# Rescheduling the last third of the adaLN / BitFFN kernel: hidden-tile quantisation, late FFN products and transposes move across PE, DVE and ACT

A Trainium2 kernel in raw Bass, reviewed for correctness before it was run.

## The reference

~~~python
import numpy as np
import jax
import jax.numpy as jnp
def _softmax(x, axis=-1):
    return jax.nn.softmax(x, axis=axis)
def _gelu(x):
    return jax.nn.gelu(x, approximate=True)
def _silu(x):
    return jax.nn.silu(x)
def _sigmoid(x):
    return jax.nn.sigmoid(x)
def _layernorm(x, axis=-1, eps=1e-05):
    m = jnp.mean(x, axis=axis, keepdims=True)
    v = jnp.var(x, axis=axis, keepdims=True)
    return (x - m) / jnp.sqrt(v + eps)
def _scatter_add(tgt, idx, src, axis=0):
    return tgt.at[idx].add(src)
def _segment_sum(src, seg, n):
    return jax.ops.segment_sum(src, seg, n)
kernel_name = 'mk_adaln_ffn_d1_seqx_r8_5de5d0'
def setup_inputs(seed: int=0):
    np.random.seed(seed)
    _w = jnp.asarray
    def _rec_inputs():
        import jax
        import jax.numpy as jnp
        _rk = jax.random.key(seed)
        x = 7.22e-05 + 1 * jax.random.normal(jax.random.fold_in(_rk, 1), (32, 32, 256), jnp.float32)
        _lenS = 32 - jax.random.randint(jax.random.fold_in(_rk, 7), (32,), 0, max(1, 32 // 4) + 1, jnp.int32)
        _lenS2 = 32 - jax.random.randint(jax.random.fold_in(_rk, 8), (32,), 0, max(1, 32 // 4) + 1, jnp.int32)
        cond_2048 = 0.0061147 + 1.02565 * jax.random.normal(jax.random.fold_in(_rk, 11), (32, 256), jnp.float32)
        return (x, cond_2048)
    x, cond_2048 = _rec_inputs()
    def _L0_cond_setup():
        import jax, jax.numpy as jnp
        import numpy as np
        DIM = 256
        H = 16
        DH = 128
        INNER = H * DH
        MLP = 4 * DIM
        B, T = (2, 256)
        EPS = 1e-06
        def _ln(x):
            mu = jnp.mean(x, axis=-1, keepdims=True)
            var = jnp.var(x, axis=-1, keepdims=True)
            return (x - mu) * jax.lax.rsqrt(var + EPS)
        key = jax.random.key(seed)
        ks = jax.random.split(key, 12)
        s = 0.02
        return {'x': jax.random.normal(ks[0], (B, T, DIM), jnp.float32), 'timestep_embed': jax.random.normal(ks[1], (B, DIM), jnp.float32), 'ada_w': jax.random.normal(ks[2], (DIM, 6 * DIM), jnp.float32) * s, 'ada_b': jnp.zeros((6 * DIM,), jnp.float32), 'qkv_w': jax.random.normal(ks[3], (DIM, 3 * INNER), jnp.float32) * s, 'qkv_b': jnp.zeros((3 * INNER,), jnp.float32), 'out_w': jax.random.normal(ks[4], (INNER, DIM), jnp.float32) * s, 'out_b': jnp.zeros((DIM,), jnp.float32), 'ffn_w1': jax.random.normal(ks[5], (DIM, MLP), jnp.float32) * s, 'ffn_b1': jnp.zeros((MLP,), jnp.float32), 'ffn_w2': jax.random.normal(ks[6], (MLP, DIM), jnp.float32) * s, 'ffn_b2': jnp.zeros((DIM,), jnp.float32)}
    _L0_cond_all = _L0_cond_setup()
    _L0_cond_in = {k: v for k, v in _L0_cond_all.items() if k in ('ada_w', 'ada_b', 'qkv_w', 'qkv_b', 'out_w', 'out_b', 'ffn_w1', 'ffn_b1', 'ffn_w2', 'ffn_b2')}
    del _L0_cond_all
    def _L0_ffn_setup():
        import jax, jax.numpy as jnp
        import numpy as np
        EPS = 1e-08
        def _rmsnorm(x, g):
            return g * (x * jax.lax.rsqrt(jnp.mean(x * x, axis=-1, keepdims=True) + EPS))
        def _act_quant(x):
            scale = 127.0 / jnp.clip(jnp.max(jnp.abs(x), axis=-1, keepdims=True), 0.0001, None)
            y = jnp.clip(jnp.round(x * scale), -128, 127) / scale
            return x + jax.lax.stop_gradient(y - x)
        def _ternary_quant(w):
            s = jnp.mean(jnp.abs(w))
            wq = jnp.round(jnp.tanh(w / (s + EPS))) * jnp.arctanh(s)
            return w + jax.lax.stop_gradient(wq - w)
        def _linear_bit(x, w, g):
            xq = _act_quant(_rmsnorm(x, g))
            wq = _ternary_quant(w)
            return jnp.einsum('bsd,od->bso', xq, wq)
        key = jax.random.key(seed)
        k = jax.random.split(key, 4)
        B, S, D, H = (4, 256, 256, 1024)
        std_up = float(np.sqrt(2.0 / (D + H)))
        std_dn = float(np.sqrt(2.0 / (H + D)))
        return {'x': jax.random.normal(k[0], (B, S, D), dtype=jnp.float32), 'w1': jax.random.normal(k[1], (H, D), dtype=jnp.float32) * std_up, 'g1': jnp.ones((D,), dtype=jnp.float32), 'w2': jax.random.normal(k[2], (H, D), dtype=jnp.float32) * std_up, 'g2': jnp.ones((D,), dtype=jnp.float32), 'w3': jax.random.normal(k[3], (D, H), dtype=jnp.float32) * std_dn, 'g3': jnp.ones((H,), dtype=jnp.float32)}
    _L0_ffn_all = _L0_ffn_setup()
    _L0_ffn_in = {k: v for k, v in _L0_ffn_all.items() if k in ('w1', 'g1', 'w2', 'g2', 'w3', 'g3')}
    del _L0_ffn_all
    return {'x': x, 'cond_2048': cond_2048, 'L0_cond_ada_w': _L0_cond_in['ada_w'], 'L0_cond_ada_b': _L0_cond_in['ada_b'], 'L0_cond_qkv_w': _L0_cond_in['qkv_w'], 'L0_cond_qkv_b': _L0_cond_in['qkv_b'], 'L0_cond_out_w': _L0_cond_in['out_w'], 'L0_cond_out_b': _L0_cond_in['out_b'], 'L0_cond_ffn_w1': _L0_cond_in['ffn_w1'], 'L0_cond_ffn_b1': _L0_cond_in['ffn_b1'], 'L0_cond_ffn_w2': _L0_cond_in['ffn_w2'], 'L0_cond_ffn_b2': _L0_cond_in['ffn_b2'], 'L0_ffn_w1': _L0_ffn_in['w1'], 'L0_ffn_g1': _L0_ffn_in['g1'], 'L0_ffn_w2': _L0_ffn_in['w2'], 'L0_ffn_g2': _L0_ffn_in['g2'], 'L0_ffn_w3': _L0_ffn_in['w3'], 'L0_ffn_g3': _L0_ffn_in['g3']}
def reference(x, cond_2048, L0_cond_ada_w, L0_cond_ada_b, L0_cond_qkv_w, L0_cond_qkv_b, L0_cond_out_w, L0_cond_out_b, L0_cond_ffn_w1, L0_cond_ffn_b1, L0_cond_ffn_w2, L0_cond_ffn_b2, L0_ffn_w1, L0_ffn_g1, L0_ffn_w2, L0_ffn_g2, L0_ffn_w3, L0_ffn_g3):
    import jax
    import jax.numpy as jnp
    def _L0_cond_ref(x, timestep_embed, ada_w, ada_b, qkv_w, qkv_b, out_w, out_b, ffn_w1, ffn_b1, ffn_w2, ffn_b2):
        import jax, jax.numpy as jnp
        import numpy as np
        DIM = 256
        H = 16
        DH = 128
        INNER = H * DH
        MLP = 4 * DIM
        B, T = (2, 256)
        EPS = 1e-06
        def _ln(x):
            mu = jnp.mean(x, axis=-1, keepdims=True)
            var = jnp.var(x, axis=-1, keepdims=True)
            return (x - mu) * jax.lax.rsqrt(var + EPS)
        Bc, Tc, D = x.shape
        ada = (timestep_embed @ ada_w + ada_b)[:, None, :]
        shift1, scale1, gate1, shift2, scale2, gate2 = jnp.split(ada, 6, axis=-1)
        x1 = _ln(x) * (1.0 + scale1) + shift1
        qkv = (x1 @ qkv_w + qkv_b).reshape(Bc, Tc, 3, H, DH)
        q, k, v = (qkv[:, :, 0], qkv[:, :, 1], qkv[:, :, 2])
        scale = DH ** (-0.5)
        attn = jnp.einsum('bthd,bshd->bhts', q, k) * scale
        attn = jax.nn.softmax(attn, axis=-1)
        attn_out = jnp.einsum('bhts,bshd->bthd', attn, v).reshape(Bc, Tc, INNER)
        attn_out = attn_out @ out_w + out_b
        x = x + gate1 * attn_out
        x2 = _ln(x) * (1.0 + scale2) + shift2
        h = jax.nn.gelu(x2 @ ffn_w1 + ffn_b1, approximate=False)
        x = x + gate2 * (h @ ffn_w2 + ffn_b2)
        return x
    def _L0_ffn_ref(x, w1, g1, w2, g2, w3, g3):
        import jax, jax.numpy as jnp
        import numpy as np
        EPS = 1e-08
        def _rmsnorm(x, g):
            return g * (x * jax.lax.rsqrt(jnp.mean(x * x, axis=-1, keepdims=True) + EPS))
        def _act_quant(x):
            scale = 127.0 / jnp.clip(jnp.max(jnp.abs(x), axis=-1, keepdims=True), 0.0001, None)
            y = jnp.clip(jnp.round(x * scale), -128, 127) / scale
            return x + jax.lax.stop_gradient(y - x)
        def _ternary_quant(w):
            s = jnp.mean(jnp.abs(w))
            wq = jnp.round(jnp.tanh(w / (s + EPS))) * jnp.arctanh(s)
            return w + jax.lax.stop_gradient(wq - w)
        def _linear_bit(x, w, g):
            xq = _act_quant(_rmsnorm(x, g))
            wq = _ternary_quant(w)
            return jnp.einsum('bsd,od->bso', xq, wq)
        swish = jax.nn.silu(_linear_bit(x, w1, g1))
        x_v = _linear_bit(x, w2, g2)
        h = swish * x_v
        return _linear_bit(h, w3, g3)
    x = x + _L0_ffn_ref(_L0_cond_ref(x, cond_2048, L0_cond_ada_w, L0_cond_ada_b, L0_cond_qkv_w, L0_cond_qkv_b, L0_cond_out_w, L0_cond_out_b, L0_cond_ffn_w1, L0_cond_ffn_b1, L0_cond_ffn_w2, L0_cond_ffn_b2), L0_ffn_w1, L0_ffn_g1, L0_ffn_w2, L0_ffn_g2, L0_ffn_w3, L0_ffn_g3)
    return x
_drawn_inputs = setup_inputs
def setup_inputs(seed=0):
    import zlib
    import numpy as np
    out = dict(_drawn_inputs(seed))
    spreads = {'L0_cond_ada_b': (0.0, 0.1),
     'L0_cond_qkv_b': (0.0, 0.1),
     'L0_cond_out_b': (0.0, 0.1),
     'L0_cond_ffn_b1': (0.0, 0.31),
     'L0_cond_ffn_b2': (0.0, 0.1),
     'L0_ffn_g1': (1.0, 0.2),
     'L0_ffn_g2': (1.0, 0.2),
     'L0_ffn_g3': (1.0, 0.2)}
    factors = {}
    for name, (base, spread) in spreads.items():
        noise = np.random.default_rng([zlib.crc32(name.encode()), seed]).standard_normal(out[name].shape)
        drawn = base * np.exp(spread * noise) if base else spread * noise
        out[name] = jnp.asarray(drawn.astype(out[name].dtype))
    for name, factor in factors.items():
        out[name] = (out[name] * factor).astype(out[name].dtype)
    return out
~~~

## The kernel before

This version passed the check below.

Parts that the change does not touch are left out, as marked.

~~~python
from contextlib import ExitStack
import concourse.bass as bass
from concourse import mybir
F32 = mybir.dt.float32
F32R = mybir.dt.float32r
BF16 = mybir.dt.bfloat16
F16 = mybir.dt.float16
FP8 = mybir.dt.float8e4
ALU = mybir.AluOpType
ACT = mybir.ActivationFunctionType
AX = mybir.AxisListType
P = 128
LN_EPS = 1e-6
RMS_EPS = 1e-8
QUANT_FLOOR = 1e-4
QUANT_CAP = 127.0 / QUANT_FLOOR
ROWS = 1.5 * 2.0 ** 10
ROUND = 1.5 * 2.0 ** 23 + 0x6600
ATANH_HALF = 0.5493061443340549
TERN_ORDER = (2, 0, 1)
SIZE = {F32: 4, F32R: 4, BF16: 2, F16: 2, FP8: 1}
class Count:
# ... lines 23 to 42 left out
def adaln_bitffn(nc, x, cond, ada_w, ada_b, qkv_w, qkv_b, out_w, out_b, ffn_w1, ffn_b1, ffn_w2, ffn_b2,
                 w1, g1, w2, g2, w3, g3, out):
    NB, TB, D = x.shape
    T = NB * TB
    NT = T // P
    KD = D // P
    INNER = out_w.shape[0]
    DH = P
    H = INNER // DH
    HG = 4
    NG = H // HG
    GC = HG * DH
    MLP = ffn_w1.shape[1]
    MT = MLP // P
    BPT = P // TB
    SM_SCALE = float(DH) ** -0.5
    QT = 2 * P
    NQ = T // QT
    QB = QT // TB
    NPROJ = HG + 2
    ADA_COPIES = 4
    HALVES = 2
    HW = GC // HALVES
    MC = MLP // 2
    HALF = 2 * NQ
    NU = 2 * HALF
    assert NG == 4 and NQ == 4 and KD == 2
    TERN_UNITS = (3, 5, 6)
# ... lines 71 to 83 left out
    gate_rows_d = nc.dram_tensor("gate_rows_scratch", (NB, 2 * D), F32, kind="Internal").ap()
# ... lines 85 to 87 left out
    with ExitStack() as ctx:
        floor = Floor(nc)
        sb, at = floor.new, floor.at
        def sem(name):
            return ctx.enter_context(nc.semaphore(name))
# ... lines 93 to 96 left out
        NBIAS = 6 * KD + 3 * H + MT
# ... lines 98 to 104 left out
        CH = 2 * KD * HW
        VW = KD * GC
        SLOT = HALVES * CH
        WO = SLOT + VW
# ... lines 109 to 210 left out
        proj_banks, att_banks, wide_banks = [ctx.enter_context(nc.psum_tensor(name, [P, 2, 512], F32))
                                             for name in ("proj_banks", "att_banks", "wide_banks")]
        proj_bank, att_bank, wide_bank = [[pair[:, i, :] for i in range(2)] for pair in (proj_banks, att_banks, wide_banks)]
        out_bank, turn_bank = [ctx.enter_context(nc.psum_tensor(name, [P, 512], F32)) for name in ("out_bank", "turn_bank")]
# ... lines 215 to 225 left out
        END_Z = [(b, t, c) for b in (NQ - 2, NQ - 1) for t in range(2) for c in range(2)]
# ... lines 227 to 489 left out
        def _(pe):
            def three_pass(dst, pairs, start=True, stop=True, late=None, each=None):
# ... lines 492 to 502 left out
                return mm
            def qk_unit(u, h, late=None):
                g, Q, c, r = group(u), quarter(u), h // (HG // HALVES), h % (HG // HALVES)
                hi, lo = w_hi[g % 2], w_lo[g % 2]
# ... lines 507 to 535 left out
            def first_qk_unit(u):
                Q = quarter(u)
# ... lines 538 to 561 left out
            def attend(u):
# ... lines 563 to 570 left out
                elif u == NU - 1:
                    pe.wait_ge(shifted, NU)
                    pe.wait_ge(v_kept, 2 * NU)
                elif u > HALF:
                    a = (u - HALF) // 2 - 2
# ... lines 576 to 634 left out
            def tern_total(p):
# ... lines 636 to 639 left out
                else:
                    pe.wait_ge(abs_read, p)
                pe.matmul(turn_bank[:, i:i + 1], ones[:, :], abs_sum[:, i:i + 1], start=True, stop=True).then_inc(abs_total, 1)
            def tern_turn(p):
                pe.wait_ge(tern_ready, p + 1)
# ... lines 645 to 655 left out
            def x2_turn(b):
                pe.wait_ge(xn2_ready, 2 * b + 2)
                if b >= 1:
                    pe.wait_ge(q_kept, 2 * b)
                for k in range(KD):
                    for j in range(2):
# ... lines 662 to 664 left out
            def end_x2_turn(b, t):
                pe.wait_ge(xn2_ready, 2 * b + t + 1)
                pe.wait_ge(at_lo_made, 2 * NU)
                for k in range(KD):
                    mm = pe.transpose(att_bank[t][:, k * P:(k + 1) * P], xn2[:, t, k * P:(k + 1) * P], ident[:, :])
# ... lines 670 to 689 left out
            def ffn2(b, t):
                if t == 0:
                    pe.wait_ge(f2_lo_made, 2)
                    pe.wait_ge(x2_scaled, b + 1)
                    if b >= 1:
                        pe.wait_ge(hq_kept, 2 * b if b == NQ - 2 else 2 * b - 1)
                tok = slice(t * P, (t + 1) * P)
                lows = ((h_lo_made, (MT // 2) * (b + 1) - 2), (h_lo_dve, 2)) if b == NQ - 2 else (
                    (h_lo_made, (MT // 2) * (b + 1)),)
                three_pass(turn_bank[:, t * D:(t + 1) * D],
                           [(h_hi[:, m, tok], h_lo[:, m, tok], f2_hi[:, m, :], f2_lo[:, m, :])
                            for m in range(MT)],
                           late=("lhsT", *lows) if t == 0 else None,
                           each=(h_hi_made, (MT // 2) * b) if t == 0 else None).then_inc(ffn2_mm, 1)
            def late_ffn2(b, t, j):
                if j == 0 and t == 0:
                    pe.wait_ge(at_lo_made, 2 * NU)
                pe.wait_ge(h_hi_made, (MT // 2) * b + j + 1)
                low = (h_lo_made, (MT // 2) * b + j + 1) if j < 2 else (h_lo_dve, j - 1)
                tok = slice(t * P, (t + 1) * P)
                last = j == MT // 2 - 1
                mm = three_pass(proj_bank[0][:, t * D:(t + 1) * D],
                                [(h_hi[:, m, tok], h_lo[:, m, tok], f2_hi[:, m, :], f2_lo[:, m, :])
                                 for m in (2 * j, 2 * j + 1)], start=(j == 0 and t == 0), stop=last and t == 1,
                                late=("lhsT", low))
                if last:
                    mm.then_inc(ffn2_mm, 1)
            def end_ffn2(b, j):
                last = MT // 2 - 1
                if j == 0:
                    pe.wait_ge(out_read, NQ)
                pe.wait_ge(h_hi_made, (MT // 2) * b + j + 1)
                for t in range(2):
                    tok = slice(t * P, (t + 1) * P)
                    mm = three_pass(out_bank[:, t * D:(t + 1) * D],
                                    [(h_hi[:, m, tok], h_lo[:, m, tok], f2_hi[:, m, :], f2_lo[:, m, :])
                                     for m in (2 * j, 2 * j + 1)], start=(j == 0 and t == 0),
                                    stop=(j == last and t == 1),
                                    late=("lhsT", (h_lo_dve, 2 + j + 1)) if t == 0 else None)
                    if j == last:
                        mm.then_inc(ffn2_mm, 1)
            def q_turn(b, t, bank=turn_bank, xg=xg, alone=False, free=False):
                if alone:
                    pe.wait_ge(q_rounded_act, 2)
                else:
                    pe.wait_ge(q_rounded, 2 * (2 * b + t + 1))
                pe.wait_ge(ffn2_read, b + 1)
                if b == NQ - 2 and t == 0:
                    pe.wait_ge(hq_kept, 2 * b)
                if t == 1 and free:
                    pe.wait_ge(gelu_done, MT * (NQ - 1))
                elif alone:
                    pe.wait_ge(mid_scaled, 2)
                elif t == 1 and not alone:
                    pe.wait_ge(q_kept, 2 * b + 1)
                dst = bank[:, t * D:(t + 1) * D].bitcast(F16)
                for i in range(2):
                    for k in range(KD):
                        mm = pe.transpose(dst[:, (i * KD + k) * P:(i * KD + k + 1) * P],
                                          rounded(xg[:, t, i, k * P:(k + 1) * P]), ident_h[:, :])
                mm.then_inc(q_turned, 1)
            def z_product(b, t, c, banks=wide_bank, held=None):
                if c == 0:
                    pe.wait_ge(q_kept, 2 * b + t + 1)
                if b < NQ - 2 and 2 * t + c > 0:
                    held = 4 * b + 2 * t + c
                for i in range(2):
                    if held is not None:
                        pe.wait_ge((silu_done, h_ready)[i], held)
                    for k in range(KD):
                        mm = pe.matmul(banks[i][:, :], qt_bf[:, b, t, i * KD + k, :], w12t[:, i, k, c * MC:(c + 1) * MC],
                                       start=(k == 0), stop=(k == KD - 1))
                mm.then_inc(z_mm, 1)
            def end_z(i):
# ... lines 764 to 766 left out
                if not earlier:
                    if end_z_banks[i] is wide_bank:
                        pe.wait_ge(gelu_done, MT * (NQ - 1))
                    elif end_z_banks[i] is att_bank:
                        pe.wait_ge(gelu_done, MT * NQ)
                    else:
                        pe.wait_ge(ffn2_read, NQ - 1)
                z_product(b, t, c, end_z_banks[i], held)
            def hq_turn(b, t, rows, bank=turn_bank):
                pe.wait_ge(hq_rounded, 2 * b + t + 1)
                if t == 0:
                    pe.wait_ge(x2_scaled, b + 2)
                    pe.wait_ge(q_kept, 2 * b + 2)
                elif bank is turn_bank:
                    pe.wait_ge(hq_kept, 2 * b + 1)
                else:
                    pe.wait_ge(at_lo_made, 2 * (HALF + 2 * b + 5))
# ... lines 784 to 787 left out
            def last_product(b, t, dst, cols, rows):
                pe.wait_ge(hq_kept, 2 * b + t + 1)
                for m in range(MT):
                    mm = pe.matmul(dst[:, cols], rows[:, m, :], w3t[:, m, :], start=(m == 0), stop=(m == MT - 1))
                mm.then_inc(last_mm, 1)
            def last_of_pair(a, b, t):
                pe.wait_ge(gelu_done, MT * b + 6)
                last_product(a, t, wide_bank[0], slice(t * D, (t + 1) * D), hqt_bf[a][t])
            def keep_running(n, bank=att_bank[1], of=ident[:, :]):
                for i in range(n):
                    pe.matmul(bank[:, 0:P], of, of, start=True, stop=True)
# ... lines 799 to 808 left out
            pe.wait_ge(bias_in, 48)
            pe.transpose(att_bank[0][:, 0:NBIAS], bias_rows, ident[0:NBIAS, 0:NBIAS]).then_inc(turned0, 1)
            x_turn(0)
            ada_cols(out_bank, 0, ada1_in, range(KD), ADA_COPIES)
            keep_running(5, of=filler)
            opening_qk()
            for u in range(HALF):
                if u > 0 and u % 2 == 0:
                    first_qk_unit(u)
                elif u > 0:
                    qk_unit(u, 0)
                if u > 0:
                    qk_unit(u, 1)
                if u in (2, 4):
                    x_turn(u // 2 + 1)
                qk_unit(u, 2)
                if u >= 1:
                    attend(u - 1)
                qk_unit(u, HG - 1)
                v_unit(u, 0)
                v_unit(u, 1)
                if u == 0:
                    ada_cols(side, 3 * D, [ada2_in, ada2_in], range(2 * KD))
                if u in (2, 4, 5):
                    tern_total((2, 4, 5).index(u))
                score(u)
                if u == 0:
                    x_turn(1)
                    gates()
                else:
                    for t in range(2):
                        out_proj(u - 1, t)
                if u in TERN_UNITS:
                    tern_turn(TERN_UNITS.index(u))
            for q in range(NQ):
                u, b, a = HALF + 2 * q, q - 1, q - 2
                qk_unit(u, 0)
                qk_unit(u, 1)
                attend(u - 1)
                qk_unit(u, 2)
                qk_unit(u, 3)
                v_unit(u, 0)
                if a >= 0:
                    q_turn(a, 0)
                v_unit(u, 1)
                if a < 0:
                    score(u)
                out_proj(u - 1, 0)
                if a >= 0:
                    pe.wait_ge(at_lo_made, 2 * u)
                    z_product(a, 0, 0)
                    q_turn(a, 1)
                    score(u)
                out_proj(u - 1, 1)
                if a >= 0:
                    z_product(a, 0, 1)
                u = u + 1
                qk_unit(u, 0)
                if a >= 0:
                    z_product(a, 1, 0)
                qk_unit(u, 1)
                if a >= 0:
                    z_product(a, 1, 1)
                qk_unit(u, 2)
                if b >= 0:
                    x2_turn(b)
                qk_unit(u, 3)
                v_unit(u, 0)
                attend(u - 1)
                v_unit(u, 1)
                score(u)
                out_proj(u - 1, 0)
                if u < NU - 1:
                    if b >= 0:
                        pe.wait_ge(at_lo_made, 2 * u)
                        ffn1(b, range(MT // 2))
                    out_proj(u - 1, 1)
                    if b >= 0:
                        ffn1(b, [MT // 2])
                    if a >= 0:
                        hq_turn(a, 0, h_tiles[0])
                    if b >= 0:
                        ffn1(b, range(MT // 2 + 1, MT))
                    if a >= 0:
                        last_of_pair(a, b, 0)
                        hq_turn(a, 1, h_tiles[1], att_bank[0])
                    if b >= 0:
                        ffn2(b, 0)
                    if a >= 0:
                        last_of_pair(a, b, 1)
                    if b >= 0:
                        ffn2(b, 1)
            a, b = NQ - 2, NQ - 1
            out_proj(NU - 2, 1)
            pe.wait_ge(at_lo_made, 2 * (NU - 1))
            ffn1(a, range(0, 2))
            attend(NU - 1)
            ffn1(a, range(2, 5))
            for t in range(2):
                out_proj(NU - 1, t)
            ffn1(a, range(5, 6))
            hq_turn(a - 1, 0, h_tiles[0])
            ffn1(a, range(6, MT))
            for j in range(3):
                late_ffn2(a, 0, j)
            hq_turn(a - 1, 1, h_tiles[1])
            for t in range(2):
                end_x2_turn(b, t)
            for j in range(3):
                late_ffn2(a, 1, j)
            for t in range(2):
                late_ffn2(a, t, 3)
            ffn1(b, range(MT), end_ffn1_bank, True)
            end_ffn2(b, 0)
            q_turn(a, 0, turn_bank, late_xg)
            end_ffn2(b, 1)
            q_turn(a, 1, wide_bank[1], late_xg, free=True)
            end_z(0)
            end_z(1)
            end_ffn2(b, 2)
            end_ffn2(b, 3)
            end_z(2)
            end_z(3)
            for t in range(2):
                last_product(a - 1, t, turn_bank, slice(t * D, (t + 1) * D), hqt_bf[a - 1][t])
            pe.wait_ge(xc_ready, NQ)
            pe.wait_ge(h_ready, 4 * a + 2)
            keep_running(8)
            q_turn(b, 0, out_bank)
            q_turn(b, 1, turn_bank, alone=True)
            end_z(4)
            end_z(5)
            end_z(6)
            end_z(7)
            for n in (2, 3, 4):
                keep_running(4, turn_bank)
                pe.wait_ge(h_ready, 4 * b + n)
            half_cols = (hqt_bf[b][0], late_hqt[1])
            def end_last(t):
                pe.wait_ge(h_ready, 4 * b + 4)
                last_product(a, t, end_last_bank[0][t], slice(0, D), (late_hqt[0], hqt_bf[a][0])[t])
            def end_hq_turn(t, bank):
                pe.wait_ge(late_rounded, t + 1)
                pe.wait_ge(h_ready, 4 * b + 2)
# ... lines 953 to 956 left out
            def half_turn(t, i):
                pe.wait_ge(hq_rounded, 2 * (NQ - 2) + 2 * t + i + 1)
                pe.wait_ge(q_kept, 2 * NQ)
                pe.wait_ge(h_ready, 4 * b + 4)
                for m in range(MT // 2):
# ... lines 962 to 965 left out
            def half_product(t, i):
                if t == 1 and i == 1:
                    pe.wait_ge(half_kept_dve, 1)
                else:
                    pe.wait_ge(half_kept, 2 * t + i + 1)
                if i == 0:
                    pe.wait_ge(hq_kept, 2 * b)
                for m in range(i * MT // 2, (i + 1) * MT // 2):
                    mm = pe.matmul(end_last_bank[1][t][:, 0:D], half_cols[t][:, m, :], w3t[:, m, :],
# ... lines 975 to 991 left out
        def _(dve):
            own = Count(startup_steps)
            steps = Count(ffn_steps)
            def after(n):
                dve.wait_ge(startup_steps, n)
            def ffn_after(n):
                dve.wait_ge(ffn_steps, n)
            dve.memset(filler, 1.0).then_inc(filler_made, 1)
# ... lines 1000 to 1076 left out
            def tern_thresholds(p):
                i = TERN_ORDER[p]
                mean = abs_mean[:, i:i + 1]
                dve.wait_ge(abs_total, p + 1)
                dve.tensor_scalar(mean, turn_bank[:, i:i + 1], 1.0 / (MLP * D), None, ALU.mult).then_inc(abs_read, 1)
                dve.wait_ge(abs_read, p + 1)
                for j, sign in enumerate((ATANH_HALF, -ATANH_HALF)):
# ... lines 1084 to 1094 left out
            def tern_ratio():
# ... lines 1096 to 1101 left out
                dve.tensor_tensor(ratio[:, :, 0], ratio[:, :, 0], ratio[:, :, 1], ALU.mult).then_inc(ratio_ready, 1)
            def keep_v(u, t):
                dve.wait_ge(projected, NPROJ * u + HG + t + 1)
                dve.wait_ge(bv_in[u % 2], 16 * (1 + u // HALF))
# ... lines 1106 to 1110 left out
            def softmax_shift(u):
# ... lines 1112 to 1117 left out
                dve.tensor_tensor(scores[:, :, :], src, row_max[:, :].unsqueeze(2).broadcast_to([P, 2 * HG, TB]),
                                  ALU.subtract).then_inc(shifted, 1)
            def softmax_norm(u):
                sc = scores[:, :, :]
                dve.wait_ge(exp_done, u + 1)
# ... lines 1123 to 1129 left out
                dve.transpose(probs_t[:, :, :], sc).then_inc(probs_turned, 1)
            def at_turn(u, p):
                dve.wait_ge(attended, 2 * u + 2)
                dve.transpose(att_from(u, p), attended_rows(u, p)).then_inc(at_turned, 1)
            def at_low(u, p):
                dve.wait_ge(at_hi_made, 2 * u + p + 1)
                dve.tensor_tensor(att_to(at_lo, p), att_from(u, p), att_to(at_hi, p).bitcast(F32),
# ... lines 1137 to 1158 left out
            def residual_stats(b, xa=xa):
                dve.wait_ge(res_done, b + 1)
                stats = [steps.up(dve.bn_stats(bn2[:, t, :], xa[:, t, :])) for t in range(2)]
                for t in range(2):
                    ffn_after(stats[t])
                    dve.bn_aggr(mv2[:, t, :], bn2[:, t, :]).then_inc(var2_ready, 1)
            def x2_norm(b, xa=xa):
                dve.wait_ge(rstd2_ready, b + 1)
                for t in range(2):
# ... lines 1168 to 1180 left out
            def end_x2_scale(b):
# ... lines 1182 to 1193 left out
                for t in range(2):
                    x2_low(b, b + t + 1, late_x2, slice(t * P, (t + 1) * P))
            def ffn_residual(b, bank=turn_bank, xa=xa, gate=gate2):
                dve.wait_ge(bias_made, b + 1)
                dve.wait_ge(ffn2_mm, 2 * b + 2)
# ... lines 1199 to 1258 left out
            def last_add(b):
                dve.wait_ge(ffn2_read, b + 1)
                dve.tensor_tensor(late_xa[:, :, :], late_xa[:, :, :], gb, ALU.add).then_inc(xc_ready, 1)
            def last_weigh(b):
                dve.wait_ge(xc_ready, b + 1)
# ... lines 1264 to 1293 left out
            def end_hidden(i, h):
# ... lines 1295 to 1297 left out
                dve.scalar_tensor_tensor(h[t][:, c * MC:(c + 1) * MC], end_z_banks[i][1][:, :], deq[:, b % 2, t, 1:2],
                                         late_swish[:, i % 4, :], ALU.mult, ALU.mult).then_inc(h_ready, 1)
            def inverse_of(b, t, maximum):
                ffn_after(maximum)
                return steps.up(dve.reciprocal(hqrec[:, b % 2, t:t + 1], hamax[:, b % 2, t:t + 1]))
            def scale_of(b, t, inverse):
                dve.wait_ge(hrms_ready, 2 * b + t + 1)
                ffn_after(inverse)
                dve.tensor_scalar(hqscale[:, b % 2, t:t + 1], hqrec[:, b % 2, t:t + 1], 127.0, hrms[:, b % 2, t:t + 1],
                                  ALU.mult, ALU.min).then_inc(hq_scaled, 1)
            def hidden(b, t, c, banks=wide_bank, h=h_tiles):
                cols = slice(c * MC, (c + 1) * MC)
                dve.wait_ge(deq_made, 2 * b + t + 1)
# ... lines 1311 to 1313 left out
            def weigh(h, g, dst):
                return steps.up(dve.tensor_tensor(dst, h, g, ALU.mult))
            def hidden_max(b, t, h):
                return steps.up(dve.tensor_reduce(hamax[:, b % 2, t:t + 1], h, AX.X, ALU.max, apply_absolute_value=True))
            def hidden_scales(b, t, maximum):
                ffn_after(maximum)
                n = steps.up(dve.reciprocal(hqrec[:, b % 2, t:t + 1], hamax[:, b % 2, t:t + 1]))
# ... lines 1321 to 1323 left out
            def hidden_deq(b, t):
# ... lines 1325 to 1327 left out
                dve.tensor_scalar(hdeq[:, b % 2, t:t + 1], hqmax[:, b % 2, t:t + 1], 0.5 / 127.0 / QUANT_CAP, alpha[:, 2:3], ALU.mult,
                                  ALU.mult).then_inc(hdeq_made, 1)
            def hidden_weigh(b, t):
                dve.wait_ge(hsq_ready, 2 * b + t + 1)
                return weigh(h_tiles[t], g3_row[:, :], h_tiles[t])
            def hidden_round(b, t, maximum):
                ffn_after(steps.up(hidden_scales(b, t, maximum)))
                dve.tensor_scalar(h_tiles[t], h_tiles[t], hqscale[:, b % 2, t:t + 1], ROUND, ALU.mult, ALU.add).then_inc(hq_rounded, 1)
                hidden_deq(b, t)
            def output(b, t, src):
# ... lines 1338 to 1396 left out
            for q in range(NQ):
                u, b, a = HALF + 2 * q, q - 1, q - 2
                if a >= 0:
                    ffn_residual(a)
                    dve.wait_ge(g_scaled, 2)
                    weighed = [quantise_weigh(a, t) for t in range(2)]
                for p in range(2):
                    at_turn(u - 1, p)
                if a >= 0:
                    ffn_after(weighed[0])
                    quantise_round(a, 0, quantise_amax(0))
                    ffn_after(weighed[1])
                    maxima = quantise_amax(1)
                if q == 0:
                    split_v(3)
                if a < 0:
                    keep_v(u, 0)
                for p in range(2):
                    at_low(u - 1, p)
                if a >= 0:
                    quantise_round(a, 1, maxima)
                    for t in range(2):
                        quantise_deq(a, t)
                    keep_v(u, 0)
                keep_v(u, 1)
                if a >= 0:
                    hidden(a, 0, 0)
                softmax_shift(u)
                if b >= 0:
                    residual(b)
                if a >= 0:
                    hidden(a, 0, 1)
                if b >= 0:
                    residual_stats(b)
                if a >= 0:
                    hidden(a, 1, 0)
                u = u + 1
                if b >= 0:
                    x2_norm(b)
                if a >= 0:
                    hidden(a, 1, 1)
                softmax_norm(u - 1)
                if b >= 0:
                    x2_scale(b)
                if a >= 0:
                    weighed = hidden_weigh(a, 0)
                if b >= 0:
                    x2_low(b, b + 1)
                for p in range(2):
                    at_turn(u - 1, p)
                keep_v(u, 0)
                for p in range(2):
                    at_low(u - 1, p)
                keep_v(u, 1)
                softmax_shift(u)
                if u == NU - 1:
                    softmax_norm(u)
                if a >= 0:
                    ffn_after(weighed)
                    maximum = hidden_max(a, 0, h_tiles[0])
                if u == NU - 1:
                    for p in range(2):
                        at_turn(u, p)
                else:
                    softmax_norm(u)
                if a >= 0:
                    hidden_round(a, 0, maximum)
                if u == NU - 1:
                    for p in range(2):
                        at_low(u, p)
                if a >= 0:
                    weighed = hidden_weigh(a, 1)
                    ffn_after(weighed)
                    hidden_round(a, 1, hidden_max(a, 1, h_tiles[1]))
                    if u < NU - 1:
                        outputs(a)
            a, b = NQ - 2, NQ - 1
            def h_low(b, j):
                m = slice(2 * j, 2 * j + 2)
                dve.wait_ge(h_hi_made, (MT // 2) * b + j + 1)
                dve.tensor_tensor(h_lo[:, m, :], hf(2 * j, 2), h_hi[:, m, :].bitcast(F32), ALU.subtract).then_inc(h_lo_dve, 1)
            residual(b, late_xa)
            residual_stats(b, late_xa)
            h_low(a, 2)
            x2_norm(b, late_xa)
            h_low(a, 3)
            end_x2_scale(b)
            ffn_residual(a, proj_bank[0])
            end_quantise(a, xa, late_xg[:, :, :, :], lambda: h_low(b, 0), lambda: h_low(b, 1))
            for j in range(2, MT // 2):
                h_low(b, j)
            half = [slice(i * MC, (i + 1) * MC) for i in range(2)]
            def scale_last(t, inverse):
                dve.wait_ge(hrms_ready, 2 * b + t + 1)
                ffn_after(inverse)
                dve.tensor_scalar(hqscale[:, b % 2, t:t + 1], hqrec[:, b % 2, t:t + 1], 127.0, hrms[:, b % 2, t:t + 1],
                                  ALU.mult, ALU.min).then_inc(hq_scaled, 1)
            def round_last(t):
                dve.wait_ge(hq_scaled, 2 + t + 1)
                for i in range(2):
                    dve.tensor_scalar(late_weighted[:, t, half[i]], late_weighted[:, t, half[i]], hqscale[:, b % 2, t:t + 1],
                                      ROUND, ALU.mult, ALU.add).then_inc(hq_rounded, 1)
            end_hidden(0, late_h)
            end_hidden(1, late_h)
            last_gate(b)
            last_add(b)
            weighed = last_weigh(b)
            maxima = last_amax(weighed)
            inverse = last_inverse(maxima)
            last_scale(b, inverse)
            last_round(b)
            product = last_product(b)
            last_deq(b, product)
            end_hidden(2, late_h)
            end_hidden(3, late_h)
            dve.wait_ge(h_weighted, 2)
            maximum0 = hidden_max(a, 0, late_hw[0])
            inverse0 = inverse_of(a, 0, maximum0)
            scale_of(a, 0, inverse0)
            end_hidden(4, h_tiles)
            end_hidden(5, h_tiles)
            dve.wait_ge(h_weighted, 4)
            maximum1 = hidden_max(a, 1, late_hw[1])
            end_hidden(6, h_tiles)
            end_hidden(7, h_tiles)
            inverse1 = inverse_of(a, 1, maximum1)
            scale_of(a, 1, inverse1)
            dve.wait_ge(h_ready, 4 * b + 4)
            weighed = weigh(h_tiles[1][:, half[1]], g3_row[:, half[1]], late_weighted[:, 1, half[1]])
            dve.wait_ge(h_weighted, 6)
            last_maximum0 = hidden_max(b, 0, late_weighted[:, 0, :])
            last_inverse0 = inverse_of(b, 0, last_maximum0)
            scale_last(0, last_inverse0)
# ... lines 1530 to 1547 left out
        def _(act):
# ... lines 1549 to 1638 left out
            def scale_rows():
# ... lines 1640 to 1642 left out
                act.activation(g3_row[:, :], g3_row[:, :], ACT.Copy, scale=QUANT_CAP).then_inc(g_scaled, 1)
            def keep_q(b, t, bank=turn_bank):
                act.wait_ge(q_turned, 2 * b + t + 1)
                act.activation(qt_bf[:, b, t, :, :], bank[:, t * D:(t + 1) * D].bitcast(F16).rearrange(
                    "p (j t) -> p j t", j=2 * KD), ACT.Copy, bias=-ROWS).then_inc(q_kept, 1)
            def silu(b, t, c, banks=wide_bank):
                n = 4 * b + 2 * t + c
# ... lines 1650 to 1664 left out
            def square_hidden(b, t, h=None, others=None):
# ... lines 1666 to 1669 left out
                if b > 1:
                    act.wait_ge(hms_ready, 2 * (b - 2) + t + 1)
                act.activation(dump, (h or h_tiles)[t], ACT.Square, accum_out=hsq_sum[:, b % 2, t:t + 1]).then_inc(hsq_ready, 1)
            def keep_hq(b, t, dst, bank=turn_bank):
                act.wait_ge(hq_turned, 2 * b + t + 1)
                act.activation(dst, bank[:, :].bitcast(F16).rearrange("p (m t) -> p m t", m=MT), ACT.Copy,
                               bias=-ROWS).then_inc(hq_kept, 1)
            act.wait_ge(ident_made, 2)
            load_table(ACT.Exp)
            act.wait_ge(turned0, 1)
            act.copy(cond_t[:, :, :].rearrange("p k b -> p (k b)"), proj_bank[0][:, 0:KD * NB]).then_inc(cols_made, 1)
            act.wait_ge(turned0, 2)
            act.copy(bias_cols[:, :], att_bank[0][:, 0:NBIAS]).then_inc(cols_made, 1)
            high_qk(0, 0)
            act.wait_ge(x1_ready, 1)
# ... lines 1685 to 1723 left out
            for q in range(NQ):
# ... lines 1725 to 1762 left out
                    at_high(u - 1, p)
                if a >= 0:
                    square_hidden(a, 1)
                exponent(u)
                if b < 0:
                    high_f2()
                    scale_rows()
                else:
                    load_table(ACT.Gelu)
                    gelu(b, 0)
                    h_high(b, 0)
                    if u == NU - 1:
                        for p in range(2):
                            at_high(u, p)
                    gelu(b, 1)
                    h_high(b, 1)
                    if 0 <= a and u < NU - 1:
                        keep_hq(a, 0, hqt_bf[a][0])
                    gelu(b, 2)
                    h_high(b, 2)
                    if u == NU - 1:
                        keep_hq(a, 0, hqt_bf[a][0])
                    gelu(b, 3)
                    h_high(b, 3)
                    if 0 <= a:
                        keep_hq(a, 1, hqt_bf[a][1], att_bank[0] if u < NU - 1 else turn_bank)
            a, b = NQ - 2, NQ - 1
            gelu(b, 0, end_ffn1_bank)
            square(a, 0)
            gelu(b, 1, end_ffn1_bank)
            h_high(b, 0)
            square(a, 1)
            gelu(b, 2, end_ffn1_bank)
            h_high(b, 1)
            gelu(b, 3, end_ffn1_bank)
            h_high(b, 2)
            keep_q(a, 0)
            h_high(b, 3)
            def late_round(t):
                act.wait_ge(hq_scaled, t + 1)
                act.activation(late_hw[t], late_hw[t], ACT.Identity, scale=hqscale[:, a % 2, t:t + 1],
                               bias=round_col[:, :]).then_inc(late_rounded, 1)
            def keep_half(t, i):
                act.wait_ge(half_turned, 2 * t + i + 1)
                act.activation((hqt_bf[b][0], late_hqt[1])[t][:, i * MT // 2:(i + 1) * MT // 2, :],
                               end_half_bank[t][i][:, 0:D].bitcast(F16).rearrange("p (m t) -> p m t", m=MT // 2), ACT.Copy,
                               bias=-ROWS).then_inc(half_kept, 1)
            def round_tile():
                act.wait_ge(q_scaled, 2)
                for i in range(2):
                    act.activation(xg[:, 1, i, :], xg[:, 1, i, :], ACT.Identity, scale=qscale[:, 1, i:i + 1],
                                   bias=round_col[:, :]).then_inc(q_rounded_act, 1)
            load_table(ACT.Silu)
            keep_q(a, 1, wide_bank[1])
            end_silu(0)
            end_silu(1)
            square_hidden(a, 0, late_h, 6)
            end_silu(2)
            square(b, 0, late_xa, 5)
            square(b, 1, late_xa, 5)
            end_silu(3)
            for t in range(2):
                act.wait_ge(last_mm, 2 * a)
                act.wait_ge(hdeq_made, 2 * (a - 1) + t + 1)
                act.wait_ge(bias_made, NQ)
                act.activation(late_gb[:, t, :], turn_bank[:, t * D:(t + 1) * D], ACT.Copy,
                               scale=hdeq[:, (a - 1) % 2, t:t + 1]).then_inc(mid_scaled, 1)
            round_tile()
            keep_q(b, 0, out_bank)
            keep_q(b, 1, turn_bank)
            end_silu(4)
            end_silu(5)
            end_silu(6)
            square_hidden(a, 1, late_h, 8)
            end_silu(7)
            square_hidden(b, 0, None, 8)
            late_round(0)
            square_hidden(b, 1, None, 8)
            late_round(1)
            keep_hq(a, 0, late_hqt[0][:, :, :])
            keep_hq(a, 1, hqt_bf[a][0], end_turn_bank)
            keep_half(0, 0)
            keep_half(0, 1)
# ... lines 1846 to 2004 left out
_INS = ["x", "cond_2048", "L0_cond_ada_w", "L0_cond_ada_b", "L0_cond_qkv_w", "L0_cond_qkv_b", "L0_cond_out_w",
        "L0_cond_out_b", "L0_cond_ffn_w1", "L0_cond_ffn_b1", "L0_cond_ffn_w2", "L0_cond_ffn_b2", "L0_ffn_w1",
        "L0_ffn_g1", "L0_ffn_w2", "L0_ffn_g2", "L0_ffn_w3", "L0_ffn_g3"]
_OUT = ((32, 32, 256), "float32")
def kernel(**inputs):
# ... lines 2010 to 2014 left out
    for name in _INS:
        a = np.ascontiguousarray(inputs[name])
        arrays[f"in_{name}"] = a
        args.append(nc.dram_tensor(f"in_{name}", a.shape, mybir.dt.from_np(a.dtype), kind="ExternalInput").ap())
    shape, dtype = _OUT
    args.append(nc.dram_tensor("out_0", shape, mybir.dt.from_np(np.dtype(dtype)), kind="ExternalOutput").ap())
# ... lines 2021 to 2024 left out
~~~

## The change

The change takes work off the critical path near the end of the kernel. The second hidden tile of quarter 1 is weighed, rounded, transposed and copied later, so that quarter 3's norm, transposes and FFN products start sooner. One Q/K projection is hoisted ahead of the first ffn2 to fill a tensor-engine gap. On the vector engine, V copies and attention-output splits come before the less urgent FFN steps, and the semaphore thresholds are adjusted to the new order.

~~~diff
--- before.py
+++ after.py
@@ -734,9 +734,9 @@
                 else:
                     pe.wait_ge(q_rounded, 2 * (2 * b + t + 1))
                 pe.wait_ge(ffn2_read, b + 1)
                 if b == NQ - 2 and t == 0:
-                    pe.wait_ge(hq_kept, 2 * b)
+                    pe.wait_ge(hq_kept, 2 * b - 1)
                 if t == 1 and free:
                     pe.wait_ge(gelu_done, MT * (NQ - 1))
                 elif alone:
                     pe.wait_ge(mid_scaled, 2)
@@ -841,9 +841,10 @@
                 if u in TERN_UNITS:
                     tern_turn(TERN_UNITS.index(u))
             for q in range(NQ):
                 u, b, a = HALF + 2 * q, q - 1, q - 2
-                qk_unit(u, 0)
+                if q != 2:
+                    qk_unit(u, 0)
                 qk_unit(u, 1)
                 attend(u - 1)
                 qk_unit(u, 2)
                 qk_unit(u, 3)
@@ -891,8 +892,10 @@
                         ffn1(b, range(MT // 2 + 1, MT))
                     if a >= 0:
                         last_of_pair(a, b, 0)
                         hq_turn(a, 1, h_tiles[1], att_bank[0])
+                    if q == 1:
+                        qk_unit(u + 1, 0)
                     if b >= 0:
                         ffn2(b, 0)
                     if a >= 0:
                         last_of_pair(a, b, 1)
@@ -908,24 +911,25 @@
                 out_proj(NU - 1, t)
             ffn1(a, range(5, 6))
             hq_turn(a - 1, 0, h_tiles[0])
             ffn1(a, range(6, MT))
-            for j in range(3):
-                late_ffn2(a, 0, j)
-            hq_turn(a - 1, 1, h_tiles[1])
+            for t in range(2):
+                for j in range(2):
+                    late_ffn2(a, t, j)
             for t in range(2):
                 end_x2_turn(b, t)
-            for j in range(3):
-                late_ffn2(a, 1, j)
-            for t in range(2):
-                late_ffn2(a, t, 3)
+            for j in (2, 3):
+                for t in range(2):
+                    late_ffn2(a, t, j)
             ffn1(b, range(MT), end_ffn1_bank, True)
             end_ffn2(b, 0)
             q_turn(a, 0, turn_bank, late_xg)
             end_ffn2(b, 1)
             q_turn(a, 1, wide_bank[1], late_xg, free=True)
             end_z(0)
             end_z(1)
+            pe.wait_ge(q_kept, 2 * a + 1)
+            hq_turn(a - 1, 1, h_tiles[1])
             end_ffn2(b, 2)
             end_ffn2(b, 3)
             end_z(2)
             end_z(3)
@@ -1437,55 +1441,55 @@
                     hidden(a, 1, 1)
                 softmax_norm(u - 1)
                 if b >= 0:
                     x2_scale(b)
-                if a >= 0:
-                    weighed = hidden_weigh(a, 0)
+                keep_v(u, 0)
+                for p in range(2):
+                    at_turn(u - 1, p)
+                for p in range(2):
+                    at_low(u - 1, p)
                 if b >= 0:
                     x2_low(b, b + 1)
-                for p in range(2):
-                    at_turn(u - 1, p)
-                keep_v(u, 0)
-                for p in range(2):
-                    at_low(u - 1, p)
                 keep_v(u, 1)
                 softmax_shift(u)
                 if u == NU - 1:
                     softmax_norm(u)
                 if a >= 0:
-                    ffn_after(weighed)
-                    maximum = hidden_max(a, 0, h_tiles[0])
+                    weighed = hidden_weigh(a, 0)
                 if u == NU - 1:
                     for p in range(2):
                         at_turn(u, p)
-                else:
-                    softmax_norm(u)
-                if a >= 0:
-                    hidden_round(a, 0, maximum)
-                if u == NU - 1:
                     for p in range(2):
                         at_low(u, p)
                 if a >= 0:
-                    weighed = hidden_weigh(a, 1)
                     ffn_after(weighed)
-                    hidden_round(a, 1, hidden_max(a, 1, h_tiles[1]))
-                    if u < NU - 1:
+                    hidden_round(a, 0, hidden_max(a, 0, h_tiles[0]))
+                if u < NU - 1:
+                    if a >= 0:
+                        weighed = hidden_weigh(a, 1)
+                    softmax_norm(u)
+                    if a >= 0:
+                        ffn_after(weighed)
+                        hidden_round(a, 1, hidden_max(a, 1, h_tiles[1]))
                         outputs(a)
             a, b = NQ - 2, NQ - 1
             def h_low(b, j):
                 m = slice(2 * j, 2 * j + 2)
                 dve.wait_ge(h_hi_made, (MT // 2) * b + j + 1)
                 dve.tensor_tensor(h_lo[:, m, :], hf(2 * j, 2), h_hi[:, m, :].bitcast(F32), ALU.subtract).then_inc(h_lo_dve, 1)
             residual(b, late_xa)
             residual_stats(b, late_xa)
+            weighed = hidden_weigh(a - 1, 1)
+            x2_norm(b, late_xa)
             h_low(a, 2)
-            x2_norm(b, late_xa)
             h_low(a, 3)
             end_x2_scale(b)
             ffn_residual(a, proj_bank[0])
             end_quantise(a, xa, late_xg[:, :, :, :], lambda: h_low(b, 0), lambda: h_low(b, 1))
             for j in range(2, MT // 2):
                 h_low(b, j)
+            ffn_after(weighed)
+            hidden_round(a - 1, 1, hidden_max(a - 1, 1, h_tiles[1]))
             half = [slice(i * MC, (i + 1) * MC) for i in range(2)]
             def scale_last(t, inverse):
                 dve.wait_ge(hrms_ready, 2 * b + t + 1)
                 ffn_after(inverse)
@@ -1783,10 +1787,10 @@
                     if u == NU - 1:
                         keep_hq(a, 0, hqt_bf[a][0])
                     gelu(b, 3)
                     h_high(b, 3)
-                    if 0 <= a:
-                        keep_hq(a, 1, hqt_bf[a][1], att_bank[0] if u < NU - 1 else turn_bank)
+                    if 0 <= a and u < NU - 1:
+                        keep_hq(a, 1, hqt_bf[a][1], att_bank[0])
             a, b = NQ - 2, NQ - 1
             gelu(b, 0, end_ffn1_bank)
             square(a, 0)
             gelu(b, 1, end_ffn1_bank)
@@ -1815,8 +1819,9 @@
             load_table(ACT.Silu)
             keep_q(a, 1, wide_bank[1])
             end_silu(0)
             end_silu(1)
+            keep_hq(a - 1, 1, hqt_bf[a - 1][1])
             square_hidden(a, 0, late_h, 6)
             end_silu(2)
             square(b, 0, late_xa, 5)
             square(b, 1, late_xa, 5)
~~~

## The check

The check is the build for the chip, then a run in the instruction-level simulator with its race detector on. The run must end, and the outputs must be finite and agree with the reference within bounds. The ways it can end:

A. it passes
B. a data race: two accesses to the same memory (SBUF, PSUM or DRAM) that nothing orders, a PSUM bank conflict among them
C. a semaphore race: a wait that different increments can meet, or an increment or clear that is not ordered with a wait and can change what the wait sees
D. deadlock or hang: instructions wait on each other for ever, whether the build finds the cycle, the simulator stops, or the run times out
E. NaN or inf turns up in an output or on the way
F. wrong values: finite, but they differ from the reference by more than the check allows
G. a read of memory that was never written or still holds another tile's data, or an access out of bounds
H. the build refuses the kernel: no space, an operand or instruction that the hardware rules do not allow, or a check of the builder such as low-precision accumulation
I. the chip stops the program with an error

## The review, before the run

Constants: NQ=4, NU=16, HALF=8, MT=8. In the tail, a=2 and b=3, so the moved tile is (1,1).

**turn_bank after the move (least trusted).** `hq_turn(a - 1, 1, h_tiles[1])` fills the whole of `turn_bank`: eight fp16 128-column transposes, 2 KiB.
- Entry is covered. The explicit `pe.wait_ge(q_kept, 2 * a + 1)` is 5, which means `keep_q(2,0)` has read its half. `hq_kept >= 3` means `keep_hq(1,0)` is done.
- The reader is ACT's new `keep_hq(a - 1, 1, hqt_bf[a - 1][1])`, which reads `bank[:, :]` and raises `hq_kept` from 3 to 4.
- The next PE writer of the bank is `last_product(a - 1, t, turn_bank, slice(t * D, (t + 1) * D), ...)`. Its only wait is `pe.wait_ge(hq_kept, 2 * b + t + 1)` with b=1. For t=0 that is 3, already met by `keep_hq(1,0)`. Only t=1 asks for 4.
- So PE may write columns 0:256 with `start=True` while ACT still reads them.

The old order was safe: `q_turn(2,0)` stood between the two and waited for `hq_kept >= 4`. That wait is now 3, necessarily, since (1,1) is copied later.

Could a PE wait between the transpose and the product order them?
- `end_ffn2(3,2)` and `end_ffn2(3,3)` wait for `h_hi_made` and for `h_lo_dve` 5 and 6. DVE raises those before `hidden_round(1,1)`, so they say nothing about the copy.
- `end_z(2)` waits for `q_kept >= 6`. `keep_q(2,1)` precedes `keep_hq(1,1)` on ACT.
- `end_z(3)` waits for the silu and hidden steps of whichever earlier product used its banks. `keep_running(8)` writes `att_bank[1]` after only `h_ready >= 10`, so product 3 is not in att. `q_turn(2,1)` occupies `wide_bank[1]`, so wide cannot serve products 0 or 1. The likely rotation is proj, att, wide, proj, giving a threshold of 9. `end_silu(0)` and `end_silu(1)` both precede `keep_hq(1,1)`. Only an immediate reuse of product 2's banks would cover the copy, and that is unlikely.

No visible line orders the ACT read before the PE write. The Trainium skill's PSUM page says a TensorE write and a ScalarE access in one bank and quadrant must be separated by a semaphore. Simulated timing probably lets the copy finish first, so the values could be right, but the pair stays unordered.

**Second suspicion: V buffer.** For odd u, `keep_v(u, 0)` now precedes `at_turn(u - 1, p)`, while PE runs `v_unit(u, 0)` before `attend(u - 1)`. The old order implied that `attend(u - 1)` had finished. If V is not double-buffered and no wait in `keep_v` covers `attend(u - 1)`, this is another race; the buffer lines are not shown.

**Deadlock in the tail.** PE `hq_turn(1,1)` needs `hq_rounded >= 4`. That needs DVE past `h_low(3,3)`, which needs ACT `h_high(3,3)`, which needs `keep_q(2,0)`, which needs `q_turn(2,0)`, earlier on PE. ACT reaches `keep_hq(1,1)` after `end_silu(1)`, whose product is also earlier. No cycle.

**Counts.**
- `hq_rounded` runs 1 to 4 in tile order.
- `hq_kept` is 4 for the moved copy, then 5 and 6 for quarter 2, matching the later waits.
- `ffn2_mm` still gets one increment per t.

**late_ffn2 reorder.** `start` is set only at j=0, t=0, which is still issued first. Columns of t=1 find clear bits and overwrite. `h_lo_dve` 1 and 2 match `h_low(2,2)` and `h_low(2,3)`. Safe.

**Hoisted qk_unit(12,0).** It crosses only `ffn2(0,0)` and `ffn2(0,1)`, which write `turn_bank`, and is issued exactly once. The proj bank it uses is freed by unit 11's `softmax_shift`. Safe on the visible code.

**h_tiles[1] lives longer.** `end_hidden(6)` and `end_hidden(7)` overwrite it after PE products issued behind the transpose, so the reuse is ordered. Aliasing with a hidden late buffer cannot be excluded.

**Numerics and shapes.** The arithmetic is unchanged, and `hdeq`, `hqscale` and `hqt_bf[1][1]` keep their slots and readers.

Chances: A 12%, B 77%, C 2%, D 4%, E 0.5%, F 3%, G 1%, H 0.3%, I 0.2%.

Forecast: B

## The result

The version failed with a data race.

~~~text
PsumBankConflict: PSUM bank conflict (core 0): PE WRITE(turn_bank) and the earlier Activation READ(turn_bank) both use PSUM bank 7, partitions 0-31, and nothing orders them: the earlier instruction is Activation instruction #305 and engine PE is only synchronized with Activation instructions through #303. Two engines may not access one 2048-byte PSUM bank within the same 32-partition quadrant at the same time, reads included and whether or not their bytes overlap (here partitions 0-127 on Activation and 0-127 on PE): the bank is one single-ported RAM per partition and the hardware does not arbitrate. On trn2 the NEFF runs to completion and NRT reports TRAINIUM_NC_ERROR_TYPE_PSUM_COLLISION (NRT_EXEC_COMPLETED_WITH_ERR, code 1004), a colliding read can return corrupted data and a colliding Activation or DVE write is mostly dropped; measured for every pairing of a PE write, an Activation read or write and a DVE read or write in one block, clean across quadrants and across banks. Order the two with a semaphore wait, or put them on different banks. (neuron-cc's scheduler fences such pairs, in a pass concourse does not run; Tile serializes the accesses to each PSUM bank.)
Prior Instruction I-5640 : ACT Activation wait:S[hq_turned]>=4 out=[dt.bfloat16@hqt_odd_127_set+1024:[[4096, 128], [1, 1024]]] in=[dt.float16@turn_bank_set:[[1024, 128], [1, 1024]], -1536, 1, 0] func=ActivationFunctionType.Copy  update:S[hq_kept]++1
Current Instruction I-3856 :  PE Matmult wait:S[hq_kept]>=3 out=[dt.float32@turn_bank_set:[[512, 128], [1, 256]]] in=[dt.float8e4@w3t_91_set:[[2048, 128], [1, 256]], dt.bfloat16@qt_bf_128_set+1024:[[4096, 128], [1, 128]]] start_tensor_calc=True stop_tensor_calc=False tile_size=(128, 128) tile_position=(0, 0) 
~~~

## The repair

A later version passed the same check. Against the failing version:

~~~diff
--- before.py
+++ after.py
@@ -927,18 +927,19 @@
             q_turn(a, 1, wide_bank[1], late_xg, free=True)
             end_z(0)
             end_z(1)
             pe.wait_ge(q_kept, 2 * a + 1)
             hq_turn(a - 1, 1, h_tiles[1])
             end_ffn2(b, 2)
             end_ffn2(b, 3)
             end_z(2)
             end_z(3)
+            pe.wait_ge(hq_kept, 2 * a)
             for t in range(2):
                 last_product(a - 1, t, turn_bank, slice(t * D, (t + 1) * D), hqt_bf[a - 1][t])
             pe.wait_ge(xc_ready, NQ)
             pe.wait_ge(h_ready, 4 * a + 2)
             keep_running(8)
             q_turn(b, 0, out_bank)
             q_turn(b, 1, turn_bank, alone=True)
             end_z(4)
             end_z(5)
~~~

## Why

**The fault.** In the tail a=2 and b=3. The moved hidden tile belongs to quarter 1 and t=1, called (1,1) here.

PE transposes it into `turn_bank` with `hq_turn(a - 1, 1, h_tiles[1])`. ACT copies it out with the new line `keep_hq(a - 1, 1, hqt_bf[a - 1][1])`. That copy waits for `hq_turned` >= 2·1+1+1 = 4, as the prior instruction in the message does. It reads `bank[:, :]` as 1024 fp16 elements, which is the whole 2 KiB bank.

The next PE writer of the bank is `last_product(a - 1, t, turn_bank, slice(t * D, (t + 1) * D), hqt_bf[a - 1][t])`. Its guard is `pe.wait_ge(hq_kept, 2 * b + t + 1)` with b=1. For t=0 the threshold is 3, which is the wait on the current instruction in the message.

Every `hq_kept` increment in the code shown comes from `keep_hq` on ACT:
- The trip q=2 gives (0,0) and (0,1).
- The trip q=3 gives (1,0), the third increment.
- The moved copy (1,1) is the fourth.

So 3 is already met when (1,0) is done and says nothing of the copy still reading the bank. The threshold is right for the data that product (1,0) reads. It does not show that its destination bank is free. The t=1 product asks for 4 and is safe.

**Why it was safe before.** `hq_turn(1,1)` and its copy used to come before `q_turn(a, 0, turn_bank, late_xg)`. That call waited for `hq_kept` >= 2·2 = 4, so every later PE instruction was ordered after the copy. The product was covered by that wait without naming it.

The change moved the transpose behind `q_turn(a, 0, ...)` and lowered the threshold there to `2 * b - 1`, that is 3. The lowering was needed. In the new PE order the waiter, `q_turn(2,0)`, stands first and `hq_turn(1,1)` later. A wait for 4 would therefore need a copy whose input PE had not yet issued. The guard left its old place and no new one was put before the product.

The PE waits between the transpose and the product do not cover the copy. `end_ffn2(b, 2)` and `end_ffn2(b, 3)` wait for `h_lo_dve` 5 and 6, which DVE raises before it rounds the tile. `end_z(2)` waits for `q_kept` >= 6, and `keep_q(a, 1, wide_bank[1])` precedes the copy on ACT. The message confirms the gap: PE is synchronised with ACT only through #303, and the copy is #305.

**The repair.** The one added line, `pe.wait_ge(hq_kept, 2 * a)`, waits for 4 ahead of both products. The visible increments all come from ACT in program order, so the fourth means that the (1,1) copy has completed. The read is then truly ordered before the write. This cures the fault rather than silencing the check.

It adds no cycle: the transpose that the copy needs is earlier on PE, and the repaired version ran to its end. It makes the t=1 product's own wait for 4 redundant.

Nothing else changed in the repair. The hoisted `qk_unit`, the `late_ffn2` reordering and the DVE reordering stayed as they were and passed, so they are not causes.

**Not settled.** The message shows missing order, not that the two accesses overlapped in time or that any value was wrong. It does not say which PE wait produced the bound #303, and the code shown does not settle it: `end_z` is left out in part and `end_silu` entirely.

## On a chip

Yes, if the timing lets them meet: the Trainium skill's PSUM page says that a TensorE write and a ScalarE read in one bank and quadrant raise `PSUM_COLLISION` (status 1004) and can corrupt the read. The product also overwrites the first 1 KiB per partition of the 2 KiB that the copy reads, so by the code `hqt_bf[1][1]` could take wrong values. No chip run is shown, so how often the two would overlap is unknown.

## The review in hindsight

The review named the fault and chose the right letter. The deciding step was to take the next PE writer of `turn_bank` after the moved transpose and work out its threshold: "For t=0 that is 3, already met by `keep_hq(1,0)`." It then found the lost guard in `q_turn(2,0)` and went through the intervening PE waits one by one.

Its argument about `end_z(3)` rested on a guessed bank rotation, which it marked as likely only. The message supports the conclusion, synchronisation only through #303, but not the rotation itself.

The second suspicion, `keep_v(u, 0)` ahead of `at_turn(u - 1, p)`, was left open. The repaired version keeps that order and passes, so the race detector found no race there. The remark that simulated timing "probably lets the copy finish first" is not tested by the run.

## What to carry to other kernels

When a transpose and its copy-out move past a wait, or a wait's threshold is lowered, list every later instruction that relied on that wait, including those that only reuse the bank. For each reuse of a PSUM bank, check two things separately: that the operands are ready, and that the last reader of the destination bank is done. A counter that proves the first can be one short for the second, as 3 against 4 was here.
